# A change to a kernel

A Trainium2 kernel in raw Bass. Each change is traced through the code before it is run; then its result is given, and at the end why.

## The inputs

The reference program's inputs, by name, type and shape:

~~~text
x: float32 [8, 512, 512]
ctx_768: float32 [8, 512, 384]
L0_xattn_Wv: float32 [256, 512]
L0_xattn_bv: float32 [256]
L0_xattn_Wt: float32 [256, 384]
L0_xattn_bt: float32 [256]
L0_ffn_w1: float32 [2048, 512]
L0_ffn_conv_w: float32 [2048, 1, 3]
L0_ffn_conv_b: float32 [2048]
L0_ffn_w2: float32 [512, 2048]
L1_xattn_w_q: float32 [512, 512]
L1_xattn_b_q: float32 [512]
L1_xattn_w_k: float32 [384, 512]
L1_xattn_b_k: float32 [512]
L1_xattn_w_v: float32 [384, 512]
L1_xattn_b_v: float32 [512]
L1_xattn_w_o: float32 [512, 512]
L1_xattn_b_o: float32 [512]
L1_ffn_W_r: float32 [512, 512]
L1_ffn_W_k: float32 [512, 512]
L1_ffn_W_v: float32 [512, 512]
L1_ffn_mu_r: float32 [512]
L1_ffn_mu_k: float32 [512]
~~~

## The kernel

This version passes the check below. Parts that the changes do not touch are left out, as marked.

~~~python
from contextlib import ExitStack
import numpy as np
import concourse.bass as bass
from concourse import mybir
F32 = mybir.dt.float32
F16 = mybir.dt.float16
BF16 = mybir.dt.bfloat16
ALU = mybir.AluOpType
ACT = mybir.ActivationFunctionType
AX = mybir.AxisListType
P = 128
B, S, D = 8, 512, 512
DC, H0, F = 384, 256, 2048
NH, DH = 16, 32
TT = S // P
KD, KC, KH, KF = D // P, DC // P, H0 // P, F // P
# ... lines 17 to 19 left out
ROUND = 1.5 * 2.0 ** 23
WS = 64.0
# ... lines 22 to 24 left out
    def __init__(self, sem, per, by=1, credited=None):
        self.sem, self.per, self.by = sem, per, by
# ... lines 27 to 30 left out
    def wait(self, eng, b, k):
        n = self.count(b, k)
        if isinstance(n, int) and n <= 1:
            return
        eng.wait_ge(self.sem, n)
        if not isinstance(n, int) and eng.engine in (mybir.EngineType.Pool, mybir.EngineType.DVE, mybir.EngineType.SP):
            eng.nop(nofuse=True)
def program(nc, x_d, ctx_d, wv_d, bv_d, wt_d, bt_d, w1_d, cw_d, cb_d, w2_d,
            wq_d, bq_d, wk_d, bk_d, wvv_d, bvv_d, wo_d, bo_d, wr_d, wkk_d, wvo_d, mur_d, muk_d, out_d):
    with ExitStack() as ctx:
        X = ctx.enter_context(nc.sbuf_tensor("X", [P, B * TT * D], F32))
        ident = ctx.enter_context(nc.sbuf_tensor("ident", [P, P], F32))
        ones = ctx.enter_context(nc.sbuf_tensor("ones", [P, P], F32))
        mhalf = ctx.enter_context(nc.sbuf_tensor("mhalf", [P, TT], F32))
# ... lines 45 to 52 stand in the diff
                   mu=sm("mu", [P, 2 * KD]), omu=sm("omu", [P, 2 * KD]))
        rows_of = lambda x, lo, hi: x[:, lo * S:hi * S].rearrange("p (c s) -> p c s", s=S)
        zz, cx = env["zz"], env["cx"]
        env.update(rows_of=rows_of, zh=rows_of(zz, 0, KD), zl=rows_of(zz, KD, 2 * KD),
                   cf=cx[:, 0:2 * KC * S].bitcast(F32).rearrange("p (c s) -> p c s", s=S),
# ... lines 58 to 66 stand in the diff
    with nc.Block() as block:
        @block.sync
        def _(e):
            for t in tallies:
                e.sem_inc(t.sem, 1 + (t.per * t.by if t in done else 0))
def norm_tools(env, a, sem, tally, load=None, parts=False):
    nc, X, tile = env["nc"], env["X"], env["tile"]
    st, mv, ve, rstd, z = a["st"], a["mv"], a["ve"], a["rstd"], a["z"]
    s_st, s_mv, s_ve, s_rstd, s_z, s_T = (tally(n, per) for n, per in
                                          (("st", TT), ("mv", TT), ("ve", 1), ("rstd", 1), ("z", TT), ("T", KD)))
    def stats(e, b, q):
        if load is not None and q == 0:
            load.wait(e, b, 1)
        e.bn_stats(st[:, q, :], tile(b, q)).then_inc(s_st.sem, 1)
    def moments(e, b):
        for q in range(TT):
            s_st.wait(e, b, q + 1)
            e.bn_aggr(mv[:, q, :], st[:, q, :]).then_inc(s_mv.sem, 1)
    def normalise(e, b, tiles=range(TT)):
# ... lines 86 to 101 left out
        e.tensor_tensor(rstd[:, :], ve[:, :], env["mhalf"][:, :], ALU.pow).then_inc(s_rstd.sem, 1)
    def chunk(e, b, c, bank, src=None):
        for q in range(TT):
            last = e.transpose(bank[:, q * P:(q + 1) * P], (src or z)[:, q, c * P:(c + 1) * P], env["ident"][:, :])
        last.then_inc(s_T.sem, 1)
    def tensor(e, b, T, free, ready=None, src=None):
# ... lines 108 to 114 left out
def load_split(items, s_raw, s_hi, s_lo):
    def sync(e, which=range(len(items))):
        for n in which:
            src, stage, hi, lo = items[n]
            e.dma_start(stage.rearrange("p (c n) -> p c n", n=src.shape[2]), src).then_inc(s_raw[n], 16)
    def scalar(e, which=range(len(items))):
        for n in which:
            src, stage, hi, lo = items[n]
            e.wait_ge(s_raw[n], 16)
            e.activation(hi, stage, ACT.Copy, scale=WS).then_inc(s_hi, 1)
    def vector(e, which=range(len(items))):
        for n in which:
            src, stage, hi, lo = items[n]
            e.wait_ge(s_hi, n + 1)
            e.scalar_tensor_tensor(lo, stage, WS, hi, ALU.mult, ALU.subtract).then_inc(s_lo, 1)
    return sync, scalar, vector
# ... lines 131 to 137 stand in the diff
        sem = lambda n: ctx.enter_context(nc.semaphore("a_" + n))
        a = dict(st=sb("st", [P, TT, 6]), mv=sb("mv", [P, TT, 2]), ve=sb("ve", [P, TT]), rstd=sb("rstd", [P, TT]),
                 z=env["z"])
        zh, zl, cf, ch, cl = (env[k] for k in ("zh", "zl", "cf", "ch", "cl"))
# ... lines 142 to 178 stand in the diff
            e.dma_start(X[:, 0:TT * D].rearrange("p (q d) -> p q d", d=D),
                        x_d[0:S, :].rearrange("(q p) d -> p q d", p=P)).then_inc(s_x.sem, 16)
            e.dma_start(cf[:, :, :], ctx_d[0:DC, :].rearrange("(c p) s -> p c s", p=P)).then_inc(s_cf.sem, 16)
            ws(e)
            e.dma_start(bias[:, 0:KH], bv_d).then_inc(s_bias, 16)
            e.dma_start(bias[:, KH:2 * KH], bt_d).then_inc(s_bias, 16)
            def body(b):
                s_x.wait(e, b, 0)
                e.dma_start(X[:, bass.ds(b * (TT * D), TT * D)].rearrange("p (q d) -> p q d", d=D),
                            x_d[bass.ds(b * S, S), :].rearrange("(q p) d -> p q d", p=P)).then_inc(s_x.sem, 16)
                s_cl.wait(e, b, 0)
                e.dma_start(cf[:, :, :], ctx_d[bass.ds(b * DC, DC), :].rearrange("(c p) s -> p c s", p=P))\
                    .then_inc(s_cf.sem, 16)
            batches(e, 1, B, body)
        @block.gpsimd
        def _(e):
            e.memset(ident[:, :], 0.0).then_inc(s_const, 1)
            e.memset(ones[:, :], 1.0).then_inc(s_const, 1)
            e.memset(env["mhalf"][:, :], -0.5).then_inc(s_const, 1)
# ... lines 198 to 203 stand in the diff
            def split(b, i):
# ... lines 205 to 209 left out
            def add(b):
                for q in range(TT):
                    s_y.wait(e, b, q + 1)
                    e.tensor_tensor(tile(b, q), tile(b, q), y[:, q % 2, :], ALU.add).then_inc(s_add.sem, 1)
            def centre(b):
                s_rstd.wait(e, b, 1)
# ... lines 216 to 221 stand in the diff
            def step(b, last):
                split(b, 0)
                split(b, 1)
                if not last:
                    ln_p(e, b + 1)
                    centre(b + 1)
                split(b, 2)
# ... lines 229 to 235 stand in the diff
            def high(b, c):
                s_proj.wait(e, b, 0)
                s_T.wait(e, b, c + 1)
                e.activation(zh[:, c, :], T[c][:, :], ACT.Copy).then_inc(s_zh.sem, 1)
# ... lines 240 to 252 left out
            def normalised(b, q):
                s_nmr.wait(e, b, 2)
                s_T.wait(e, b, 0)
                e.activation(z[:, q, :], tile(b, q), ACT.Identity, bias=nmr[:, q:q + 1], scale=rstd[:, q:q + 1])\
                    .then_inc(s_z.sem, 1)
# ... lines 258 to 265 left out
            def root_v(b):
                s_norm.wait(e, b, 2)
                e.activation(nv[:, :], NV[:, 0:TT], ACT.Sqrt).then_inc(s_root.sem, 1)
# ... lines 269 to 271 left out
            for c in range(KD):
# ... lines 273 to 281 stand in the diff
                root_t(b)
                if not last:
# ... lines 284 to 295 stand in the diff
            def low(b, c):
# ... lines 297 to 307 stand in the diff
                e.reciprocal(NT[:, :], nt[:, :]).then_inc(s_rec.sem, 1)
                s_root.wait(e, b, 2)
                e.reciprocal(rv[:, :], nv[:, :]).then_inc(s_rec.sem, 1)
# ... lines 311 to 326 left out
            for c in range(KD):
                low(0, c)
# ... lines 329 to 335 stand in the diff
                weigh(b, 0)
                weigh(b, 1)
                weight(b, 2)
# ... lines 339 to 347 stand in the diff
            e.wait_ge(s_const, 4)
# ... lines 349 to 366 left out
            def norms_t(b):
                s_w.wait(e, b, 0)
                s_sq.wait(e, b, KH)
                for m in range(KH):
                    last = e.matmul(NT[:, :], ones[:, :], sq[:, KH + m, :], start=(m == 0), stop=(m == KH - 1))
                last.then_inc(s_norm.sem, 1)
# ... lines 373 to 378 stand in the diff
                                        start=(m == 0), stop=(m == KH - 1))
                if tiles[-1] == TT - 1:
                    last.then_inc(s_norm.sem, 1)
            def dots(b, q):
                s_pl.wait(e, b, 2 * KH)
                s_y.wait(e, b, 0)
                for m in range(KH):
                    rows = slice(q * P, (q + 1) * P)
                    e.matmul(DB[q][:, :], ph[:, m, rows], ph[:, KH + m, :], start=(m == 0), stop=False)
# ... lines 388 to 418 stand in the diff
        sb = lambda n, shape, dt=F32: ctx.enter_context(nc.sbuf_tensor("f_" + n, shape, dt))
# ... lines 420 to 432 stand in the diff
        zz, wq, wkv, cf, ch = (env[k] for k in ("zz", "wq", "wkv", "cf", "ch"))
        zh = lambda odd, c: (zz, wq)[odd][:, c * S:(c + 1) * S]
        zl = lambda odd, c: (zz, wq)[odd][:, (KD + c) * S:(KD + c + 1) * S]
        raw_q = w1q[:, 0:2 * KD * D].bitcast(F32)
# ... lines 437 to 445 stand in the diff
        NY, NTP = 4, 3
        ORDER = tuple(range(NG, KF)) + tuple(range(NG))
# ... lines 448 to 450 left out
        GROUPS = ((0, NG), (NG, 14), (14, KF))
        SHIFT = 1536.0
# ... lines 453 to 466 stand in the diff
                                                 (("aT", 1), ("am2", 3), ("rs2", 1), ("bc", 1), ("s2b", 1)))
        s_u, s_gq = tally("u", KF), tally("gq", KF - len(BY_ACT))
# ... lines 469 to 475 stand in the diff
        nact = lambda r: sum(i < r for i in BY_ACT)
        hb = lambda odd, j: HB[(j + odd) % NHB][:, :]
        first_bank = lambda c: banks[3 - c % 2]
# ... lines 479 to 492 left out
        def steps(e, step):
            step(0, 0, False, False, True, True)
            step(1, 1, True, False, True, True)
            with e.Fori(1, B // 2 - 1) as pair:
                step(pair * 2, 0, True, True, True, True)
# ... lines 498 to 521 stand in the diff
                if r == 0:
                    s_s2b.wait(e, b, 1)
                o = g(odd, ORDER[r])
                e.tensor_tensor(o, o, s2b[:, :], ALU.mult).then_inc(s_u.sem, 1)
# ... lines 526 to 530 left out
            def centre(b):
                s_rstd.wait(e, b, 1)
                e.tensor_tensor(nmr[:, :], mv[:, :, 0], rstd[:, :], ALU.mult).then_inc(s_nmr.sem, 1)
                s_nmr.wait(e, b, 1)
                e.tensor_scalar(nmr[:, :], nmr[:, :], -1.0, None, ALU.mult).then_inc(s_nmr.sem, 1)
            def step(b, odd, has_a, has_c, ahead, ahead2, extra=False):
                for j in range(KF):
                    if has_c:
                        for r in in_step(lambda r: SCALED[r] - KF, j):
                            scaled(b - 2, odd, r)
                    if has_a:
                        for r in in_step(lambda r: SCALED[r], j):
                            scaled(b - 1, 1 - odd, r)
                    if ahead2 and j == 9:
# ... lines 545 to 552 stand in the diff
            for r in (12, 13, 14, 15):
                scaled(B - 2, 0, r)
        @block.scalar
        def _(e):
            def high(b, odd, c, bank):
                s_h.wait(e, b - 1, 0)
                s_T.wait(e, b, c + 1)
                e.activation(zh(odd, c), bank[:, :], ACT.Copy).then_inc(s_zh.sem, 1)
            def middle(b, odd, j):
                s_g.wait(e, b, j - NY + 1)
                s_h.wait(e, b, j + 1)
                e.activation(y[j % NY], hb(odd, j), ACT.Identity, bias=cb[:, j:j + 1],
                             scale=cwm[:, 3 * j + 1:3 * j + 2]).then_inc(s_y.sem, 1)
# ... lines 566 to 581 left out
            def rescaled(b, q):
                s_am.wait(e, b, 3)
                e.activation(z[:, q, :], z[:, q, :], ACT.Identity, scale=s1[:, q:q + 1], bias=round_c[:, 0:1])\
                    .then_inc(s_r1.sem, 1)
            def normalised(b, q):
                s_nmr.wait(e, b, 2)
                s_T.wait(e, b, 0)
                e.activation(z[:, q, :], tile(b, q), ACT.Identity, bias=nmr[:, q:q + 1], scale=rstd[:, q:q + 1])\
                    .then_inc(s_z.sem, 1)
            def spread_out(b):
# ... lines 592 to 601 stand in the diff
                for j in range(KF):
# ... lines 603 to 616 left out
                        spread_out(b - 1)
# ... lines 618 to 626 stand in the diff
                    late_by = 0 if has_a else 2
                    if ahead and j - late_by in (4, 5):
                        rescaled(b + 1, 2 * (j - late_by - 4))
                        rescaled(b + 1, 2 * (j - late_by - 4) + 1)
# ... lines 631 to 658 stand in the diff
            spread_out(B - 1)
            for r in range(KF):
# ... lines 661 to 691 stand in the diff
                s_am.wait(e, b, 1)
                e.tensor_scalar(rs1[:, :], am[:, :], 1e-5, 1.0 / 127.0, ALU.max, ALU.mult).then_inc(s_am.sem, 1)
                s_am.wait(e, b, 2)
                e.reciprocal(s1[:, :], rs1[:, :]).then_inc(s_am.sem, 1)
            def rescale(b, q):
                s_r1.wait(e, b, q + 1)
                e.tensor_scalar(z[:, q, :], z[:, q, :], ROUND, rs1[:, q:q + 1], ALU.subtract, ALU.mult)\
                    .then_inc(s_r2.sem, 1)
            def low(b, odd, c, bank):
                s_zh.wait(e, b, c + 1)
                e.tensor_tensor(zl(odd, c), bank[:, :], zh(odd, c), ALU.subtract).then_inc(s_zl.sem, 1)
# ... lines 703 to 745 left out
            def step(b, odd, has_a, has_c, ahead, ahead2, extra=False):
                for j in range(KF):
# ... lines 748 to 752 left out
                    if has_a:
                        for r in in_step(dve_step, j):
# ... lines 755 to 761 stand in the diff
                        largest(b - 1, 1 - odd, 2)
# ... lines 763 to 779 left out
                    if ahead2:
                        for q in in_step(lambda q: (4, 5, 6, 6)[q] if q < TT else -1, j):
                            stats(e, b + 2, q)
# ... lines 783 to 805 stand in the diff
            whole(B - 2, 0, 15)
# ... lines 807 to 811 left out
            for r in range(KF):
                o = g(1, ORDER[r])
# ... lines 814 to 820 stand in the diff
        @block.tensor
        def _(e):
# ... lines 823 to 859 left out
            def transposed(b, c, has_c, extra):
                if c == 0:
                    (s_z if extra else s_r2).wait(e, b, TT)
                    s_s2b.wait(e, b - 1, 0)
                elif has_c:
                    s_res.wait(e, b - 3, c)
                chunk(e, b, c, zbank(c))
            def step(b, odd, has_a, has_c, ahead, ahead2, extra=False):
                for j in range(KF):
# ... lines 869 to 872 left out
                    if has_a:
# ... lines 874 to 880 stand in the diff
                                            start=(i == 0), stop=(i == KF - 1))
# ... lines 882 to 901 stand in the diff
# ... lines 902 to 910 left out
def softmax_attention(env, ctx_d, bq_d, bk_d, wv_d, bv_d, wo_d, bo_d, wr_d, wkk_d, mur_d, muk_d):
    nc, X, tile, banks, ident, ones = (env[k] for k in ("nc", "X", "tile", "banks", "ident", "ones"))
# ... lines 913 to 929 left out
    with ExitStack() as ctx:
        sb = lambda n, shape, dt=F32: ctx.enter_context(nc.sbuf_tensor("s_" + n, shape, dt))
        sem = lambda n: ctx.enter_context(nc.semaphore("s_" + n))
        credited = []
        tally = lambda n, per, by=1: Tally(sem(n), per, by, credited)
        z = sb("z", [P, TT, D])
        a = dict(st=sb("st", [P, TT, 6]), mv=sb("mv", [P, TT, 2]), ve=sb("ve", [P, TT]), rstd=sb("rstd", [P, TT]),
                 z=z)
        zz, cx, wq, wkv, mu, omu = (env[k] for k in ("zz", "cx", "wq", "wkv", "mu", "omu"))
        rows_of, zh, zl, cf, ch, cl = (env[k] for k in ("rows_of", "zh", "zl", "cf", "ch", "cl"))
# ... lines 940 to 959 left out
        s_hi, s_lo, s_b, s_c = (sem(n) for n in ("hi", "lo", "b", "c"))
        s_raw = [sem(f"raw{i}") for i in range(4)]
        s_cf = tally("cf", 1, 16)
        s_zh, s_zl, s_ch, s_cl = tally("zh", KD), tally("zl", KD), tally("ch", KC), tally("cl", 1)
# ... lines 964 to 974 left out
        begun = len(credited)
        s_part, s_xf, s_xh, s_xl = (tally(n, 2 * KD) for n in ("part", "xf", "xh", "xl"))
        norm_env = dict(env, tile=lambda b, q: tile(0 if isinstance(b, int) and b == B else b, q))
        stats, moments, normalise, ln_p, chunk, ln_t, s_T, s_z, s_rstd = norm_tools(norm_env, a, sem, tally, parts=True)
        es = E[:, :, :].rearrange("p u s -> p (u s)")
        ws, wa, wvec = load_split([(d.rearrange("(c p) n -> p c n", p=P), st[:, o:o + k * D], wh[n][:, :], wl[n][:, :])
                                   for n, k, d, st, o in (("v", KC, wv_d, es, 0), ("o", KD, wo_d, es, KD * D))],
                                  s_raw, s_hi, s_lo)
        def group(b, m, ahead):
            return (b, m + ahead) if m + ahead < NG else (b + 1, m + ahead - NG)
        def steps(step, e, unrolled=False):
# ... lines 986 to 1050 left out
            def low(b, m, w):
                s_sh[(m - 1) % NG][w].wait(e, b, NSH if m else 0)
                s_qkh.wait(e, b, 2 * m + w + 1)
                e.tensor_tensor(qkl[:, w, :], qkf[:, :], qkh[:, w, :], ALU.subtract).then_inc(s_qkl.sem, 1)
# ... lines 1055 to 1116 left out
            def high(b, c, bank):
                s_p.wait(e, b, -1)
                s_T.wait(e, b, c + 1)
                e.activation(zh[:, c, :], bank[:, :], ACT.Copy).then_inc(s_zh.sem, 1)
# ... lines 1121 to 1247 left out
            def low(b, c, bank):
                s_zh.wait(e, b, c + 1)
                e.tensor_tensor(zl[:, c, :], bank[:, :], zh[:, c, :], ALU.subtract)\
                    .then_inc(s_zl.sem, 1)
# ... lines 1252 to 1403 left out
            def transposed(b, c, end=False):
                if c == 0:
                    s_z.wait(e, b, TT)
                take(7)
                chunk(e, b, c, R7)
                reader[7] = (s_zh if end else s_zl, b, c + 1)
# ... lines 1410 to 1482 left out
def channel_mix(env, wvo_d, out_d):
    nc, X, tile, banks, ident = (env[k] for k in ("nc", "X", "tile", "banks", "ident"))
    with ExitStack() as ctx:
        sb = lambda n, shape, dt=F32: ctx.enter_context(nc.sbuf_tensor("m_" + n, shape, dt))
        sem = lambda n: ctx.enter_context(nc.semaphore("m_" + n))
        credited = []
        tally = lambda n, per, by=1: Tally(sem(n), per, by, credited)
        a = dict(st=sb("st", [P, TT, 6]), mv=sb("mv", [P, TT, 2]), ve=sb("ve", [P, TT]), rstd=sb("rstd", [P, TT]),
                 z=sb("z", [P, TT, D]))
        zz, cx, wq, wkv, mu, omu = (env[k] for k in ("zz", "cx", "wq", "wkv", "mu", "omu"))
        stage = sb("stage", [P, KD * D])
# ... lines 1494 to 1501 left out
        T, KB, RB, VB = banks[0:2], banks[2:4], banks[4:6], banks[6:8]
        s_hi, s_lo = sem("hi"), sem("lo")
        s_raw = [sem("raw")]
# ... lines 1505 to 1510 left out
        ln_v, ln_p, ln_t, s_T, s_z = norm_tools(env, a, sem, tally)
        ws, wa, wvec = load_split([(wvo_d.rearrange("(c p) n -> p c n", p=P), stage[:, :], wh[2], wl[2])], s_raw, s_hi, s_lo)
# ... lines 1513 to 1537 left out
            def step(b, last):
                if not last:
                    ln_p(e, b + 1)
                squared(b)
                if not last:
                    mixed(b + 1)
# ... lines 1544 to 1548 left out
            def transposed(b):
                s_xf.wait(e, b, 0)
                for c in range(KD):
                    s_T.wait(e, b, c + 1)
                    e.activation(zf[:, c, 1:S + 1], T[c % 2][:, :], ACT.Copy).then_inc(s_zf.sem, 1)
# ... lines 1554 to 1662 left out
            def step(b, last, first=False):
                keys(b)
                if not last:
                    ln_t(e, b + 1, T, s_zf)
                gates(b)
                if first:
                    e.wait_ge(s_lo, 1)
                values(b)
# ... lines 1671 to 1707 left out
~~~

## The check

Each version is built for the chip and then run in the instruction-level simulator with its race detector on. The run must end, and the outputs must be finite and agree with the reference within bounds. A version can fail by a data race, a semaphore race, a deadlock, NaN or inf, wrong values, a read of memory that it has not written, or a refusal by the build. The simulator fills memory that was never written with NaN and refuses most reads of bytes that still belong to an earlier tile.

## Change 1, to the kernel above

~~~diff
--- before.py
+++ after.py
@@ -45,8 +45,7 @@
         banks = [ctx.enter_context(nc.psum_tensor(f"bank{i}", [P, 512], F32)) for i in range(8)]
         def tile(b, q):
             return X[:, bass.ds(b * (TT * D) + q * D, D)]
-        wsum = ctx.enter_context(nc.sbuf_tensor("wsum", [P, 2 * B], F32))
-        env = dict(nc=nc, wsum=wsum, X=X, ident=ident, ones=ones, mhalf=mhalf, banks=banks, tile=tile)
+        env = dict(nc=nc, X=X, ident=ident, ones=ones, mhalf=mhalf, banks=banks, tile=tile)
         sm = lambda n, shape, dt=F32: ctx.enter_context(nc.sbuf_tensor("sm_" + n, shape, dt))
         env.update(zz=sm("zz", [P, 2 * KD * (S + 1)], F16), cx=sm("cx", [P, 4 * KD * S], F16),
                    wq=sm("wq", [P, 2 * KD * D], F16), wkv=sm("wkv", [P, 4 * KC * D], F16),
@@ -58,9 +57,22 @@
                    ch=rows_of(cx, 2 * KC, 3 * KC), cl=rows_of(cx, 3 * KC, 4 * KC),
                    z=env["wkv"][:, 0:2 * TT * D].bitcast(F32).rearrange("p (q d) -> p q d", d=D))
         with ExitStack() as ffn:
-            raw = [ffn.enter_context(nc.sbuf_tensor(n, [P, KD * F], F32)) for n in ("w1raw", "w2raw")]
-            cosine_attention(env, x_d, ctx_d, wv_d, bv_d, wt_d, bt_d, raw, w1_d, w2_d)
-            ternary_ffn(env, raw, w1_d, cw_d, cb_d, w2_d, ctx_d, wq_d, wk_d)
+            raw = [ffn.enter_context(nc.sbuf_tensor(n, [P, k], F32))
+                   for n, k in (("w1raw", KD * F + 4 * KH * S), ("w2raw", KD * F))]
+            fm = lambda n, shape, dt=F32: ffn.enter_context(nc.sbuf_tensor("f_" + n, shape, dt))
+            env.update(w1q=raw[0][:, 0:KD * F // 2].bitcast(F16), cb=fm("cb", [P, KF]), cwm=fm("cwm", [P, 3 * KF]),
+                       am=fm("am", [P, TT]), s1=fm("s1", [P, TT]), rs1=fm("rs1", [P, TT]),
+                       wm=fm("wm", [P, 2]), wr=fm("wr", [P, 2]), nround=fm("nround", [P, 1]), round_c=fm("round", [P, 1]))
+            f_sem = lambda n: ffn.enter_context(nc.semaphore("f_" + n))
+            f_credited = []
+            f_tally = lambda n, per: Tally(f_sem(n), per, 1, f_credited)
+            env.update(f=dict(st=fm("st", [P, TT, 6]), mv=fm("mv", [P, TT, 2]), ve=fm("ve", [P, TT]),
+                              rstd=fm("rstd", [P, TT]), z=env["z"]),
+                       f_am=f_tally("am", 3), f_r1=f_tally("r1", TT), f_r2=f_tally("r2", TT), f_credited=f_credited)
+            f_tile = lambda b, q: tile(0 if isinstance(b, int) and b == B else b, q)
+            env.update(f_norm=norm_tools(dict(env, tile=f_tile), env["f"], f_sem, f_tally, parts=True))
+            cosine_attention(env, x_d, ctx_d, wv_d, bv_d, wt_d, bt_d, raw, w1_d, w2_d, cw_d, cb_d)
+            ternary_ffn(env, raw, w2_d, ctx_d, wq_d, wk_d)
         softmax_attention(env, ctx_d, bq_d, bk_d, wvv_d, bvv_d, wo_d, bo_d, wr_d, wkk_d, mur_d, muk_d)
         channel_mix(env, wvo_d, out_d)
 def credit(nc, tallies, done=()):
@@ -131,7 +143,7 @@
 def batches(eng, first, last, body):
     with eng.Fori(first, last) as b:
         body(b)
-def cosine_attention(env, x_d, ctx_d, wv_d, bv_d, wt_d, bt_d, raw, w1_d, w2_d):
+def cosine_attention(env, x_d, ctx_d, wv_d, bv_d, wt_d, bt_d, raw, w1_d, w2_d, cw_d, cb_d):
     nc, X, tile, banks, ident, ones = (env[k] for k in ("nc", "X", "tile", "banks", "ident", "ones"))
     with ExitStack() as ctx:
         sb = lambda n, shape, dt=F32: ctx.enter_context(nc.sbuf_tensor("a_" + n, shape, dt))
@@ -142,37 +154,47 @@
         wvh, wvl = sb("wvh", [P, KD * H0], F16), sb("wvl", [P, KD * H0], F16)
         wth, wtl = sb("wth", [P, KC * H0], F16), sb("wtl", [P, KC * H0], F16)
         bias = sb("bias", [P, 2 * KH])
-        pf, sq = sb("pf", [P, 2 * KH, S]), sb("sq", [P, 2 * KH, S])
+        stage = raw[0][:, KD * F:]
+        pf, sq = (stage[:, k * 2 * KH * S:(k + 1) * 2 * KH * S].rearrange("p (m s) -> p m s", s=S) for k in range(2))
         ph, pl = (env["rows_of"](env["wq"], k * 2 * KH, (k + 1) * 2 * KH) for k in range(2))
         nt, nmr = sb("nt", [P, S]), sb("nmr", [P, TT])
         nv, rv = sb("nv", [P, TT]), sb("rv", [P, TT])
         w, y = sb("w", [P, 2, S]), sb("y", [P, 2, S])
         z, mv, rstd = a["z"], a["mv"], a["rstd"]
+        cw = sb("cw", [P, 3 * KF])
+        am, s1, rs1, s_am, s_r1, s_r2 = (env[k] for k in ("am", "s1", "rs1", "f_am", "f_r1", "f_r2"))
+        cb, cwm, wm, wr, w1q, nround, round_c = (env[k] for k in ("cb", "cwm", "wm", "wr", "w1q", "nround", "round_c"))
+        PARTS = (4, 8)
+        wsum, totals = sb("wsum", [P, sum(PARTS)]), sb("total", [P, 2])
+        SUMS = {0: ((0, 0),), 1: ((0, 1), (1, 0), (1, 1)), 2: ((0, 2), (0, 3)), 3: ((1, 2),), 4: ((1, 3),), 5: ((1, 4),),
+                6: ((1, 5),), B - 1: ((1, 6), (1, 7))}
+        QUANT, STATS_AT = {3: 0, 4: 1, 5: 2, 6: 3}, 1
         T, PB, NT, NV, DB = banks[0:2] + banks[6:8], banks[2:4], banks[4], banks[5], banks[6:8] + banks[2:4]
         credited = []
         tally = lambda n, per, by=1: Tally(sem(n), per, by, credited)
         s_x, s_cf = tally("x", 1, 16), tally("cf", 1, 16)
         s_hi, s_lo, s_bias, s_const, s_ws = (sem(n) for n in ("hi", "lo", "bias", "const", "ws"))
-        s_raw, s_next = [sem(f"raw{i}") for i in range(2)], [sem(f"next{i}") for i in range(2)]
+        s_raw, LOADED = [sem(f"raw{i}") for i in range(2)], (64, 32)
         s_zh, s_zl = tally("zh", KD), tally("zl", KD)
         s_ch, s_cl = tally("ch", 1), tally("cl", 1)
         s_proj, s_pf, s_sq = tally("proj", 2 * KH), tally("pf", 2 * KH), tally("sq", 2 * KH)
         s_ph, s_pl = tally("ph", 2 * KH), tally("pl", 2 * KH)
         s_norm, s_root, s_rec = tally("norm", 2), tally("root", 2), tally("rec", 2)
         s_nmr = tally("nmr", 2)
+        s_wp, s_wm, s_wt = (sem(n) for n in ("wp", "wm", "wt"))
         s_dot, s_w, s_y, s_add = tally("dot", TT), tally("w", TT), tally("y", TT), tally("add", TT)
         order = [*range(KH, 2 * KH), *range(KH)]
         stats, moments, normalise, ln_p, chunk, ln_t, s_T, s_z, s_rstd = norm_tools(env, a, sem, tally, s_x, parts=True)
-        stage = pf[:, :, :].rearrange("p m s -> p (m s)")
+        f_stats, f_moments, f_normalise, f_ln_p, f_chunk, _, f_T, f_z, f_rstd = \
+            env["f_norm"]
         ws, wa, wvec = load_split([
             (wv_d.rearrange("(c p) n -> p c n", p=P), stage[:, 0:KD * H0], wvh[:, :], wvl[:, :]),
             (wt_d.rearrange("(c p) n -> p c n", p=P), stage[:, KD * H0:(KD + KC) * H0], wth[:, :], wtl[:, :])],
             s_raw, s_hi, s_lo)
         def steps(e, step):
-            step(0, False)
-            batches(e, 1, B - 1, lambda b: step(b, False))
-            step(B - 1, True)
-        credit(nc, credited)
+            for b in range(B):
+                step(b, b == B - 1)
+        credit(nc, [*credited, *env["f_credited"]])
         block = ctx.enter_context(nc.Block())
         @block.sync
         def _(e):
@@ -198,6 +220,8 @@
             e.wait_ge(s_const, 3)
             e.affine_select(out=ident[:, :], in_=ident[:, :], compare_op=ALU.not_equal, fill=1.0,
                             base=0, pattern=[[-1, P]], channel_multiplier=1).then_inc(s_const, 1)
+            e.memset(nround[:, :], -ROUND).then_inc(s_const, 1)
+            e.memset(round_c[:, :], ROUND).then_inc(s_const, 1)
             def context(b):
                 s_ch.wait(e, b, 1)
                 e.tensor_tensor(cl[:, :, :], cf[:, :, :], ch[:, :, :], ALU.subtract).then_inc(s_cl.sem, 1)
@@ -216,6 +240,10 @@
                 e.tensor_tensor(nmr[:, :], mv[:, :, 0], rstd[:, :], ALU.mult).then_inc(s_nmr.sem, 1)
                 s_nmr.wait(e, b, 1)
                 e.tensor_scalar(nmr[:, :], nmr[:, :], -1.0, None, ALU.mult).then_inc(s_nmr.sem, 1)
+            def rescale(q):
+                s_r1.wait(e, 0, q + 1)
+                e.tensor_scalar(z[:, q, :], z[:, q, :], ROUND, rs1[:, q:q + 1], ALU.subtract, ALU.mult)\
+                    .then_inc(s_r2.sem, 1)
             ln_p(e, 0)
             centre(0)
             context(0)
@@ -229,7 +257,12 @@
                 split(b, 3)
                 if not last:
                     context(b + 1)
+                else:
+                    for q in range(TT):
+                        rescale(q)
                 add(b)
+                if b == STATS_AT:
+                    f_ln_p(e, 0)
             steps(e, step)
         @block.scalar
         def _(e):
@@ -273,9 +306,24 @@
                 high(0, c)
             context(0)
             e.wait_ge(s_bias, 32)
+            def rescaled(q):
+                s_am.wait(e, 0, 3)
+                e.activation(z[:, q, :], z[:, q, :], ACT.Identity, scale=s1[:, q:q + 1], bias=round_c[:, 0:1])\
+                    .then_inc(s_r1.sem, 1)
+            def settled(i):
+                e.wait_ge(s_wt, 2 * (i + 1))
+                piece = slice(i * F, (i + 1) * F)
+                e.activation(w1q[:, piece], raw[0][:, piece], ACT.Identity, bias=nround[:, 0:1])
+            def high_f(c):
+                s_proj.wait(e, B, 0)
+                f_T.wait(e, 0, c + 1)
+                e.activation(zh[:, c, :], T[c][:, :], ACT.Copy).then_inc(s_zh.sem, 1)
+            e.wait_ge(s_const, 6)
             for n, (r, src) in enumerate(zip(raw, (w1_d, w2_d))):
-                e.dma_start(r[:, :].rearrange("p (c n) -> p c n", n=src.shape[1]),
-                            src.rearrange("(c p) n -> p c n", p=P)).then_inc(s_next[n], 16)
+                e.dma_start(r[:, 0:KD * F].rearrange("p (c n) -> p c n", n=src.shape[1]),
+                            src.rearrange("(c p) n -> p c n", p=P)).then_inc(s_raw[n], 16)
+            e.dma_start(cw[:, :], cw_d).then_inc(s_raw[0], 16)
+            e.dma_start(cb[:, :], cb_d).then_inc(s_raw[0], 16)
             def step(b, last):
                 for i in range(2 * KH):
                     project(b, i)
@@ -284,12 +332,22 @@
                     context(b + 1)
                     normalised(b + 1, 0)
                     normalised(b + 1, 1)
+                else:
+                    rescaled(0)
+                    rescaled(1)
                 root_v(b)
                 if not last:
                     normalised(b + 1, 2)
                     normalised(b + 1, 3)
+                    if b in QUANT:
+                        settled(QUANT[b])
                     for c in range(KD):
                         high(b + 1, c)
+                else:
+                    rescaled(2)
+                    rescaled(3)
+                    for c in range(KD):
+                        high_f(c)
             steps(e, step)
         @block.vector
         def _(e):
@@ -297,11 +355,39 @@
                 s_zh.wait(e, b, c + 1)
                 e.tensor_tensor(zl[:, c, :], T[c][:, :], zh[:, c, :], ALU.subtract).then_inc(s_zl.sem, 1)
             def weights(b):
-                n = KD * F // B
-                for i, r in enumerate(raw):
-                    e.wait_ge(s_next[i], 16)
-                    e.tensor_reduce(env["wsum"][:, bass.ds(b * 2 + i, 1)], r[:, bass.ds(b * n, n)], AX.X, ALU.add,
+                for i, k in SUMS[b]:
+                    n = KD * F // PARTS[i]
+                    e.wait_ge(s_raw[i], LOADED[i])
+                    e.tensor_reduce(wsum[:, i * PARTS[0] + k:i * PARTS[0] + k + 1], raw[i][:, k * n:(k + 1) * n], AX.X, ALU.add,
                                     apply_absolute_value=True).then_inc(s_ws, 1)
+            def total(i):
+                e.wait_ge(s_ws, PARTS[0] + 2 if i == 0 else sum(PARTS) + 1)
+                lo = i * PARTS[0]
+                e.tensor_reduce(totals[:, i:i + 1], wsum[:, lo:lo + PARTS[i]], AX.X, ALU.add).then_inc(s_ws, 1)
+            def weight_scale(i):
+                e.wait_ge(s_wp, i + 1)
+                e.tensor_scalar(wm[:, i:i + 1], NV[:, 8 + i:9 + i], 1.0 / (F * D), 1e-5, ALU.mult, ALU.max).then_inc(s_wm, 1)
+                e.wait_ge(s_wm, 2 * i + 1)
+                e.reciprocal(wr[:, i:i + 1], wm[:, i:i + 1]).then_inc(s_wm, 1)
+                e.wait_ge(s_wm, 2 * i + 2)
+            def conv_scales():
+                e.tensor_scalar(cwm[:, :], cw[:, :], wm[:, 0:1], None, ALU.mult)
+            def quantised(i):
+                piece = raw[0][:, i * F:(i + 1) * F]
+                e.wait_ge(s_ws, PARTS[0] + 2)
+                e.tensor_scalar(piece, piece, wr[:, 0:1], 1.0, ALU.mult, ALU.min).then_inc(s_wt, 1)
+                e.wait_ge(s_wt, 2 * i + 1)
+                e.tensor_scalar(piece, piece, -1.0, ROUND, ALU.max, ALU.add).then_inc(s_wt, 1)
+            def token_scales():
+                f_z.wait(e, 0, TT)
+                e.tensor_reduce(am[:, :], z[:, :, :], AX.X, ALU.max, apply_absolute_value=True).then_inc(s_am.sem, 1)
+                s_am.wait(e, 0, 1)
+                e.tensor_scalar(rs1[:, :], am[:, :], 1e-5, 1.0 / 127.0, ALU.max, ALU.mult).then_inc(s_am.sem, 1)
+                s_am.wait(e, 0, 2)
+                e.reciprocal(s1[:, :], rs1[:, :]).then_inc(s_am.sem, 1)
+            def low_f(c):
+                s_zh.wait(e, B, c + 1)
+                e.tensor_tensor(zl[:, c, :], T[c][:, :], zh[:, c, :], ALU.subtract).then_inc(s_zl.sem, 1)
             def reciprocals(b):
                 s_w.wait(e, b, 0)
                 s_root.wait(e, b, 1)
@@ -329,7 +415,20 @@
             def step(b, last):
                 if not last:
                     tokens(b + 1)
+                else:
+                    s_T.wait(e, b, KD)
+                    f_normalise(e, 0)
+                    token_scales()
+                if b in QUANT:
+                    if QUANT[b] == 0:
+                        weight_scale(0)
+                        conv_scales()
+                    quantised(QUANT[b])
                 weights(b)
+                if b == 2:
+                    total(0)
+                if last:
+                    total(1)
                 reciprocals(b)
                 weight(b, 0)
                 weight(b, 1)
@@ -339,9 +438,18 @@
                 weight(b, 3)
                 weigh(b, 2)
                 weigh(b, 3)
-                if not last:
-                    for c in range(KD):
+                for c in range(KD):
+                    if not last:
                         low(b + 1, c)
+                    else:
+                        low_f(c)
+                if b == STATS_AT:
+                    s_add.wait(e, 0, TT)
+                    for q in range(TT):
+                        f_stats(e, 0, q)
+                    f_moments(e, 0)
+                if last:
+                    weight_scale(1)
             steps(e, step)
         @block.tensor
         def _(e):
@@ -373,6 +481,8 @@
             def norms_v(b, tiles):
                 if tiles[0] == 0:
                     s_sq.wait(e, b, 2 * KH)
+                    if b == 3:
+                        e.wait_ge(s_wm, 1)
                 for q in tiles:
                     for m in range(KH):
                         last = e.matmul(NV[:, q:q + 1], sq[:, m, q * P:(q + 1) * P], ones[:, 0:1],
@@ -388,31 +498,41 @@
                     e.matmul(DB[q][:, :], ph[:, m, rows], pl[:, KH + m, :], start=False, stop=False)
                     last = e.matmul(DB[q][:, :], pl[:, m, rows], ph[:, KH + m, :], start=False, stop=(m == KH - 1))
                 last.then_inc(s_dot.sem, 1)
+            def total(i):
+                e.wait_ge(s_ws, sum(PARTS) + 2 if i else PARTS[0] + 3)
+                s_root.wait(e, B - 1 if i else 2, 2)
+                e.matmul(NV[:, 8 + i:9 + i], ones[:, :], totals[:, i:i + 1], start=True, stop=True).then_inc(s_wp, 1)
             def transposed(b, c, prev=None):
                 if c == 0:
-                    s_z.wait(e, b, TT)
+                    if b == B:
+                        s_r2.wait(e, 0, TT)
+                    else:
+                        s_z.wait(e, b, TT)
                 if prev is not None and c < 2:
                     s_zl.wait(e, prev, c + 1)
                 if prev is not None and c >= 2:
                     s_y.wait(e, prev, c - 1)
-                chunk(e, b, c, T[c])
+                (f_chunk if b == B else chunk)(e, 0 if b == B else b, c, T[c])
             for c in range(KD):
                 transposed(0, c)
             e.wait_ge(s_lo, 2)
             def step(b, last):
                 for i in range(2 * KH):
                     project(b, i)
+                    if b == 3 and i == 0:
+                        total(0)
                 norms_t(b)
                 norms_v(b, (0, 1))
                 dots(b, 0)
                 norms_v(b, (2, 3))
                 for q in range(1, TT):
                     dots(b, q)
-                if not last:
-                    for c in range(KD):
-                        transposed(b + 1, c, b)
+                if last:
+                    total(1)
+                for c in range(KD):
+                    transposed(b + 1, c, b)
             steps(e, step)
-def ternary_ffn(env, raw, w1_d, cw_d, cb_d, w2_d, ctx_d, wq_d, wk_d):
+def ternary_ffn(env, raw, w2_d, ctx_d, wq_d, wk_d):
     nc, X, banks, ident, ones = (env[k] for k in ("nc", "X", "banks", "ident", "ones"))
     tile = lambda b, q: env["tile"](0 if isinstance(b, int) and b == B else b, q)
     with ExitStack() as ctx:
@@ -420,13 +540,13 @@
         sem = lambda n: ctx.enter_context(nc.semaphore("f_" + n))
         credited = []
         tally = lambda n, per, by=1: Tally(sem(n), per, by, credited)
-        a = dict(st=sb("st", [P, TT, 6]), mv=sb("mv", [P, TT, 2]), ve=sb("ve", [P, TT]), rstd=sb("rstd", [P, TT]),
-                 z=env["z"])
-        z, mv, rstd = a["z"], a["mv"], a["rstd"]
-        w1q, w2q = sb("w1q", [P, KD * F], F16), sb("w2q", [P, KF * D], F16)
+        z, mv, rstd = (env["f"][k] for k in ("z", "mv", "rstd"))
+        am, s1, rs1, s_am, s_r1, s_r2 = (env[k] for k in ("am", "s1", "rs1", "f_am", "f_r1", "f_r2"))
+        w1q, cb, cwm, wm, wr, nround, round_c = (env[k] for k in ("w1q", "cb", "cwm", "wm", "wr", "nround", "round_c"))
+        w2q = sb("w2q", [P, KF * D], F16)
         w1raw, w2raw = raw
         NG, NQ = 8, 8
-        pairs = w1raw[:, :].rearrange("p (j s i) -> p j s i", s=S, i=2)
+        pairs = w1raw[:, KD * F // 2:].rearrange("p (j s i) -> p j s i", s=S, i=2)
         gq = w2raw[:, 0:NQ * S].rearrange("p (j s) -> p j s", s=S)
         whole16 = w2raw[:, 0:NQ * S].bitcast(F16).rearrange("p (j s t) -> p j s t", s=S, t=2)
         others = w2raw[:, NQ * S:].rearrange("p (j s i) -> p j s i", s=S, i=2)
@@ -437,9 +557,7 @@
         raw_k = w1q[:, 2 * KD * D:2 * (KD + KC) * D].bitcast(F32)
         next_h = (wq[:, 0:KD * D], wkv[:, 0:KC * D])
         next_l = (wq[:, KD * D:2 * KD * D], wkv[:, KC * D:2 * KC * D])
-        cw, cwm, cb = sb("cw", [P, 3 * KF]), sb("cwm", [P, 3 * KF]), sb("cb", [P, KF])
         nmr = sb("nmr", [P, TT])
-        am, s1, rs1 = sb("am", [P, TT]), sb("s1", [P, TT]), sb("rs1", [P, TT])
         am2, q2, s2, rs2 = sb("am2", [P, TT]), sb("q2", [P, TT]), sb("s2", [P, TT]), sb("rs2", [P, 2, TT])
         slot32 = lambda x, k: env[x][:, 2 * k * S:2 * (k + 1) * S].bitcast(F32)
         part, top, s2b = slot32("cx", 2), slot32("cx", 6), slot32("cx", 7)
@@ -453,14 +571,12 @@
         RAISE = ROUND + 0x6600
         y = [slot32("wkv", 4), slot32("wkv", 5), slot32("cx", 0), slot32("cx", 1)]
         t = env["cx"][:, 2 * KC * S:4 * KC * S].bitcast(F32).rearrange("p (n s) -> p n s", s=S)
-        wsum, wm, wr = sb("wsum", [P, 2]), sb("wm", [P, 2]), sb("wr", [P, 2])
-        nround, round_c, shift = sb("nround", [P, 1]), sb("round", [P, 1]), sb("shift", [P, 1])
+        shift = sb("shift", [P, 1])
         ident16, nshift, w2sum = sb("ident16", [P, P], F16), sb("nshift", [P, P], F16), sb("w2sum", [P, D], F16)
         HB, AB, OB = banks[0:3], banks[3], banks[4:8]
         NHB = len(HB)
-        s_wd, s_ws, s_wp, s_wm, s_wt, s_wq, s_c = (sem(n) for n in ("wd", "ws", "wp", "wm", "wt", "wq", "c"))
+        s_wd, s_ws, s_wt, s_wq, s_c = (sem(n) for n in ("wd", "ws", "wt", "wq", "c"))
         s_zh, s_zl = tally("zh", KD), tally("zl", KD)
-        s_am, s_r1, s_r2 = tally("am", 3), tally("r1", TT), tally("r2", TT)
         s_h, s_y, s_c1, s_g = (tally(n, KF) for n in ("h", "y", "c1", "g"))
         s_t, s_c3, s_pk = tally("t", KF), tally("c3", KF), tally("pk", 2 * len(GROUPS) - 1)
         s_aT, s_am2, s_rs2, s_bc, s_s2b = (tally(n, k) for n, k in
@@ -469,7 +585,7 @@
         s_nmr, s_ga = tally("nmr", 2), tally("ga", len(BY_ACT))
         s_l2, s_res = tally("l2", KF + TT - 1), tally("res", TT)
         s_tm = sem("tm")
-        stats, moments, normalise, ln_p, chunk, ln_t, s_T, s_z, s_rstd = norm_tools(dict(env, tile=tile), a, sem, tally, parts=True)
+        stats, moments, normalise, ln_p, chunk, ln_t, s_T, s_z, s_rstd = env["f_norm"]
         def g(odd, j):
             return (others if odd and j < NG else pairs)[:, j // 2, :, j % 2]
         on_act = lambda r: r in BY_ACT
@@ -498,24 +614,19 @@
                 step(pair * 2 + 1, 1, True, True, True, True)
             step(B - 2, 0, True, True, True, True)
             step(B - 1, 1, True, True, False, False, True)
-        credit(nc, credited)
+        credit(nc, credited, [s_nmr, s_zh, s_zl])
         block = ctx.enter_context(nc.Block())
         @block.sync
         def _(e):
-            e.dma_start(cw[:, :], cw_d).then_inc(s_wd, 16)
-            e.dma_start(cb[:, :], cb_d).then_inc(s_wd, 16)
-            e.wait_ge(s_wd, 32)
             s_h.wait(e, B - 1, KF)
             for r, d in ((raw_q, wq_d), (raw_k, wk_d)):
                 e.dma_start(r.rearrange("p (c n) -> p c n", n=D), d.rearrange("(c p) n -> p c n", p=P)).then_inc(s_wd, 16)
-            e.wait_ge(s_wd, 64)
+            e.wait_ge(s_wd, 32)
             s_g.wait(e, B - 1, KF)
             s_pk.wait(e, B - 1, s_pk.per)
             e.dma_start(cf, ctx_d[0:DC, :].rearrange("(c p) s -> p c s", p=P)).then_inc(s_wd, 16)
         @block.gpsimd
         def _(e):
-            e.memset(nround[:, :], -ROUND).then_inc(s_c, 1)
-            e.memset(round_c[:, :], ROUND).then_inc(s_c, 1)
             e.memset(shift[:, :], RAISE).then_inc(s_c, 1)
             e.memset(nshift[:, :], -SHIFT).then_inc(s_c, 1)
             def scaled(b, odd, r):
@@ -545,8 +656,6 @@
                         ln_p(e, b + 2)
                         centre(b + 2)
                     tap(b, odd, j)
-            ln_p(e, 0)
-            centre(0)
             ln_p(e, 1)
             centre(1)
             steps(e, step)
@@ -592,10 +701,9 @@
                 s_u.wait(e, b, 0)
                 s_bc.wait(e, b, 1)
                 e.activation(s2b[:, :], AB[:, :], ACT.Copy).then_inc(s_s2b.sem, 1)
-            def settled(n, i):
-                e.wait_ge(s_wt, 2 * (KD * n + i + 1))
-                r, q = ((w1raw, w1q), (w2raw, w2q))[n]
-                last = e.activation(q[:, i * F:(i + 1) * F], r[:, i * F:(i + 1) * F], ACT.Identity, bias=nround[:, 0:1])
+            def settled(i):
+                e.wait_ge(s_wt, 2 * (i + 1))
+                last = e.activation(w2q[:, i * F:(i + 1) * F], w2raw[:, i * F:(i + 1) * F], ACT.Identity, bias=nround[:, 0:1])
                 if i == KD - 1:
                     last.then_inc(s_wq, 1)
             def step(b, odd, has_a, has_c, ahead, ahead2, extra=False):
@@ -618,9 +726,9 @@
                     if not has_a and j < TT:
                         normalised(1, j)
                     if not has_a and j in (4, 6, 8, 10):
-                        settled(1, j // 2 - 2)
+                        settled(j // 2 - 2)
                     if has_a and not has_c and j == 1:
-                        e.wait_ge(s_ws, 2)
+                        e.wait_ge(s_ws, 1)
                         e.activation(w2sum[:, :], AB[:, :], ACT.Copy).then_inc(s_wq, 1)
                     if ahead2 and j >= 12:
                         normalised(b + 2, j - 12)
@@ -631,28 +739,14 @@
                     if ahead or extra:
                         for c in in_step(lambda c: (10, 11, 11, 12)[c] if c < KD else -1, j):
                             high(b + 1, 1 - odd, c, zbank(c))
-            e.wait_ge(s_c, 4)
+            e.wait_ge(s_c, 2)
             e.activation(ident16[:, :], ident[:, :], ACT.Copy).then_inc(s_c, 1)
-            for q in range(TT):
-                normalised(0, q)
-            settled(0, 0)
-            for q in range(TT):
-                rescaled(0, q)
-            settled(0, 1)
-            high(0, 0, 0, first_bank(0))
-            high(0, 0, 1, first_bank(1))
-            settled(0, 2)
-            high(0, 0, 2, first_bank(2))
-            high(0, 0, 3, first_bank(3))
-            settled(0, 3)
-            e.wait_ge(s_wm, 4)
-            e.wait_ge(s_wq, 1)
             steps(e, step)
             silu(B - 1, 1, KF - 2, True)
             silu(B - 1, 1, KF - 1, True)
             for r in (10, 11, 12, 14):
                 whole(B - 2, 0, r)
-            e.wait_ge(s_wd, 64)
+            e.wait_ge(s_wd, 32)
             s_T.wait(e, B, KD)
             for n, r in enumerate((raw_q, raw_k)):
                 e.activation(next_h[n], r, ACT.Copy, scale=WS).then_inc(s_wq, 1)
@@ -661,31 +755,18 @@
                 e.wait_ge(s_tm, r + 1)
                 slot(e, B - 1, r)
                 e.activation(gq[:, r % NQ, :], g(1, ORDER[r]), ACT.Identity, bias=shift[:, 0:1]).then_inc(s_ga.sem, 1)
-            e.wait_ge(s_wd, 80)
+            e.wait_ge(s_wd, 48)
             s_c3.wait(e, B - 1, KF)
             e.activation(ch, cf, ACT.Copy).then_inc(s_wq, 1)
         @block.vector
         def _(e):
-            def weight_scales():
-                e.tensor_reduce(wsum[:, :], env["wsum"][:, :].rearrange("p (b i) -> p i b", i=2), AX.X, ALU.add)\
-                    .then_inc(s_ws, 1)
-                e.wait_ge(s_wp, 1)
-                e.tensor_scalar(wm[:, :], HB[0][:, 0:2], 1.0 / (F * D), 1e-5, ALU.mult, ALU.max).then_inc(s_wm, 1)
-                e.wait_ge(s_wm, 1)
-                e.reciprocal(wr[:, :], wm[:, :]).then_inc(s_wm, 1)
-                e.wait_ge(s_wm, 2)
-                e.wait_ge(s_wd, 32)
-                e.tensor_scalar(cwm[:, :], cw[:, :], wm[:, 0:1], None, ALU.mult).then_inc(s_wm, 2)
-            def ratio(n, i):
-                piece = raw[n][:, i * F:(i + 1) * F]
-                e.tensor_scalar(piece, piece, wr[:, n:n + 1], 1.0, ALU.mult, ALU.min).then_inc(s_wt, 1)
-            def ternary(n, i):
-                piece = raw[n][:, i * F:(i + 1) * F]
-                e.wait_ge(s_wt, 2 * (KD * n + i) + 1)
+            def ratio(i):
+                piece = w2raw[:, i * F:(i + 1) * F]
+                e.tensor_scalar(piece, piece, wr[:, 1:2], 1.0, ALU.mult, ALU.min).then_inc(s_wt, 1)
+            def ternary(i):
+                piece = w2raw[:, i * F:(i + 1) * F]
+                e.wait_ge(s_wt, 2 * i + 1)
                 e.tensor_scalar(piece, piece, -1.0, ROUND, ALU.max, ALU.add).then_inc(s_wt, 1)
-            def quantised(n, i):
-                ratio(n, i)
-                ternary(n, i)
             def token_scales(b):
                 s_z.wait(e, b, TT)
                 e.tensor_reduce(am[:, :], z[:, :, :], AX.X, ALU.max, apply_absolute_value=True).then_inc(s_am.sem, 1)
@@ -755,7 +836,7 @@
                             if not on_act(r):
                                 whole(b - 1, 1 - odd, r)
                     if not has_a and j < 2 * KD:
-                        (ternary if j % 2 else ratio)(1, j // 2)
+                        (ternary if j % 2 else ratio)(j // 2)
                     if ahead and j == (0 if has_a else 3):
                         token_scales(b + 1)
                     if has_a and j == 1:
@@ -783,23 +864,8 @@
                         if j == 7:
                             moments(e, b + 2)
             for q in range(TT):
-                stats(e, 0, q)
-            moments(e, 0)
-            weight_scales()
-            quantised(0, 0)
-            quantised(0, 1)
-            token_scales(0)
-            quantised(0, 2)
-            for q in range(TT):
-                rescale(0, q)
-            quantised(0, 3)
-            for c in range(KD):
-                low(0, 0, c, first_bank(c))
-            for q in range(TT):
                 stats(e, 1, q)
             moments(e, 1)
-            e.wait_ge(s_wm, 4)
-            e.wait_ge(s_wq, 1)
             steps(e, step)
             largest(B - 1, 1, 2)
             whole(B - 2, 0, 13)
@@ -814,7 +880,7 @@
                 e.tensor_tensor(o, o, s2b[:, :], ALU.mult).then_inc(s_tm, 1)
             s_T.wait(e, B, KD)
             for n, r in enumerate((raw_q, raw_k)):
-                e.wait_ge(s_wq, 4 + n)
+                e.wait_ge(s_wq, 3 + n)
                 e.scalar_tensor_tensor(next_l[n], r, WS, next_h[n], ALU.mult, ALU.subtract).then_inc(s_tm, 1)
             for q in range(TT):
                 residual(B - 1, 1, q)
@@ -874,7 +940,7 @@
                         for r in in_step(lambda r: SECOND[r], j):
                             linear2(b - 1, r, ahead or extra)
                     if not has_a and j == 15:
-                        e.wait_ge(s_wq, 2)
+                        e.wait_ge(s_wq, 1)
                         s_zl.wait(e, b + 1, 1)
                         for i in range(KF):
                             last = e.matmul(AB[:, :], ident16[:, :], w2q[:, i * D:(i + 1) * D],
@@ -882,20 +948,13 @@
                         last.then_inc(s_ws, 1)
                     if has_a and j == 4:
                         if not has_c:
-                            e.wait_ge(s_wq, 3)
+                            e.wait_ge(s_wq, 2)
                         maxima(b - 1)
                     if has_a and j == 7:
                         spread(b - 1)
                     if ahead or extra:
                         for c in in_step(lambda c: (10, 11, 12, 12)[c] if c < KD else -1, j):
                             transposed(b + 1, c, has_c, extra)
-            e.wait_ge(s_ws, 1)
-            e.matmul(HB[0][:, 0:2], ones[:, :], wsum[:, :], start=True, stop=True).then_inc(s_wp, 1)
-            s_r2.wait(e, 0, TT)
-            for c in range(KD):
-                s_zl.wait(e, 0, max(c - 1, 0))
-                chunk(e, 0, c, first_bank(c))
-            e.wait_ge(s_wq, 1)
             steps(e, step)
             for r in range(1, 13):
                 linear2(B - 2, r)
~~~

### Trace

1. The hunks in order.
- Program: `wsum` leaves env. `w1raw` grows to 12288 columns. `w1q` becomes its first 4096 columns as F16. The small FFN tensors, their tallies and norm tools are made before both phases.
- Attention set-up: `pf` and `sq` become views of columns 8192 to 12287. `PARTS`, `SUMS` and `QUANT` are added, the batch loop is unrolled, and `f_credited` is credited here.
- Pool: two more memsets on `s_const`, `rescale` in the last step, `f_ln_p(e, 0)` at b = 1.
- ACT: `cw` and `cb` loads, `settled`, `rescaled`, `high_f`.
- DVE: sums, totals, weight scales, quantisation, FFN statistics, `token_scales`, `low_f`.
- PE: `total` into NV column 8 or 9 (bank 5), transposes for "batch 8".
- FFN: the whole prologue for token batch 0 and w1 goes; counts on `s_wd`, `s_wq`, `s_ws`, `s_c` are renumbered.

2. Space is near the limit, so it is added up in bytes. X 65536, ident and ones 1024, mhalf 16, zz 8208, cx 16384, wq 8192, wkv 12288, mu and omu 64 make 111712. The raws are 49152 + 32768, giving 193632. The `fm` tensors are 488, giving 194120. The attention's own: statistics 160, weights 4096 + 3072, bias 16, nt 2048, nmr/nv/rv 48, w and y 8192, cw 192, wsum and total 56, which is 17880. The total is 212000. The Trainium skill's SBUF page gives about 208 KiB, 212992 bytes. The old FFN phase's printed tensors already came to about 212404, so the old peak was higher. The new FFN phase: 194120 plus w2q 16384 and about 1640 more, near 212140. It fits.

3. Views. `pairs = w1raw[:, KD * F // 2:]` has 8192 columns, 8 × 512 × 2. It overlaps neither `w1q` (columns 0 to 4095) nor needs the raw weights, since all four pieces are settled by b = 6. The staged loads use 1792 columns of the 2048 in `pf`; the w1 DMA ends at column 8191. These do not meet.

4. Load counts. `s_raw[0]`: 16 from staging, then w1, cw and cb reach 64; `s_raw[1]` reaches 32. `LOADED = (64, 32)` asks for the full sum, so no partial completion of a DMA can satisfy it. The new DMAs come from ACT, which is also the engine that waits for 16 in `scalar`; its call stands in unprinted lines ahead of the unchanged ones.

5. `s_ws` by hand. b = 0: 1; b = 1: 4; b = 2: 6, then `total(0)` waits 4 + 2 = 6 and makes 7. PE waits 7. b = 3 to 6: 8, 9, 10, 11; b = 7: 13. `total(1)` waits 13 and makes 14, which PE awaits. All increments are DVE's, a strict FIFO. Part indices 0 to 3 and 0 to 7 each appear once.

6. Can bank 5 collide, or can a start flag spoil an open group? `total(0)` runs after `project(3, 0)` and behind `s_root.wait(e, 2, 2)`, so ACT's read of NV for batch 2 is over and no group is open. DVE reads NV column 8 after `s_wp` ≥ 1, and `if b == 3: e.wait_ge(s_wm, 1)` holds PE's next NV write until that read has completed. `total(1)` waits for `s_root` of batch 7, after all of `norms_v`. Bank 5 is closed in both cases.

7. Deadlock at b = 3? DVE waits in `weight_scale(0)` for PE's `total(0)`, which needs `project(3, 0)`; that needs Pool's `cl` for batch 3, made in Pool's step 2, and the `y` that DVE finished in step 2. PE's wait on `s_wm` needs DVE only after that. No cycle.

8. In-place narrowing. `settled(0)` reads fp32 columns 0 to 2047 and writes fp16 over columns 0 to 1023. Output k lies at byte 2k, input k at byte 4k, so a write only lands on inputs no later than k. `settled(1)` writes columns 1024 to 2047, read by `settled(0)`, but only behind `s_wt` 4, which DVE raises after it has waited for ACT's `high(4, c)`, issued behind `settled(0)`; `settled(2)` writes 2048 to 3071, read by `settled(1)`, and is ordered in the same way. `s_wt` values 2, 4, 6, 8 order DVE's quantised pieces before them, and DVE never returns to an old piece. The sums over w1 end at b = 2, before the first quantisation at b = 3.

9. FFN statistics of batch 0 at b = 1. DVE waits `s_add.wait(e, 0, TT)`, so the tile has its residual. Pool reaches `f_ln_p(e, 0)` after `add(1)` and waits for moments whose Pool needs, `add(0)` among them, all stand before it in Pool's queue. It advances.

10. The last step and `z`. DVE overwrites `z` only after `s_T.wait(e, b, KD)` for b = 7, so PE has read batch 7. The body of `normalise` is left out, so its own waits are unseen. ACT's `rescaled` follows `s_am` 3, Pool's `rescale` follows `s_r1`, PE follows `s_r2` 4. The operands are SBUF, so Pool may read them.

11. Does that chain cycle with `add(7)`, which now stands behind `rescale`? `rescaled(2)` comes after `root_v(7)`, which needs `norms_v(7)`, which comes after `dots(7, 0)`, which needs Pool's four splits; these precede the rescales. DVE's later `weigh` may wait for `add`, but PE's transposes c = 2, 3 need only the first two `s_y`. ACT puts both rescales before `high_f`. The chain ends.

12. T banks and `zh`. `high_f` waits `s_proj` for batch 8, start count, so every projection has finished reading zh and zl; `low_f` follows `s_zh`. Banks 0 and 1 wait for `s_zl` of batch 7, banks 6 and 7 for `s_y`, as DB[0] and DB[1] require.

13. FFN counters. Batch 0 no longer increments the local `s_nmr`, `s_zh`, `s_zl`; `credit(nc, credited, [s_nmr, s_zh, s_zl])` adds a batch to each. The shared tallies got theirs in the attention: `f_z`, `f_T`, `s_r1` and `s_r2` 4 each, `s_am` 3. They are credited once only.

14. Removed waits. `s_wm` 4 guarded cwm and wr, now written in the earlier block. `s_wq`: w2 is 1, w2sum 2, raw_q 3, raw_k 4, matching `3 + n`. `s_wd` gives 32 and 48. `s_c` has 2 memsets before ident16; any waiter in unprinted lines cannot be judged. `s_const` 6 covers round_c and nround before ACT uses them; PE's wait for 4 still means affine_select, since Pool issues the new memsets later.

15. Nothing printed breaks. The riskiest new access is the reuse of NV for the weight totals, closed by `e.wait_ge(s_wm, 1)` and the `s_root` waits; next is the in-place fp16 write. Remaining doubt lies in left-out bodies and the tight space. The forecast is a pass.

Verdict before the run: it passes the check (chance of passing: 82 in 100).

### Result

The version passed the check. It also gave the right result on a Trainium2 chip.

## Why change 1 passed

A near version failed with a data race:

~~~text
PsumBankConflict: PSUM bank conflict (core 0): PE WRITE(bank5) and the earlier DVE READ(bank5) both use PSUM bank 5, partitions 0-31, and nothing orders them: the earlier instruction is DVE instruction #104 and engine PE is only synchronized with DVE instructions through #95.
Prior Instruction I-1073 : DVE TensorScalarPtr wait:S[a_wp]>=1 out=[dt.float32@f_wm_set:[[2, 128], [1, 1]]] in=[dt.float32@bank5_set+8:[[512, 128], [1, 1]], 0.00000095367431640625, 0.00001] op0=AluOpType.mult reverse0=False op1=AluOpType.max reverse1=False apply_transpose=False is_tensor_scalar_addr=False is_scalar_tensor_tensor=False is_tensor_tensor_scan=False negate_second_output=False  update:S[a_wm]++1
[cut]
~~~

From that version to this one (the hunks that bear on the fault; 17 others are left out):

~~~diff
--- before.py
+++ after.py
@@ -366,5 +372,4 @@
                 e.wait_ge(s_wm, 2 * i + 2)
             def conv_scales():
-                e.wait_ge(s_wd, 32)
                 e.tensor_scalar(cwm[:, :], cw[:, :], wm[:, 0:1], None, ALU.mult)
             def quantised(i):
@@ -477,4 +482,6 @@
                 if tiles[0] == 0:
                     s_sq.wait(e, b, 2 * KH)
+                    if b == 3:
+                        e.wait_ge(s_wm, 1)
                 for q in tiles:
                     for m in range(KH):
~~~

The riskiest place is bank 5. `total(i)` writes `NV[:, 8 + i:9 + i]`, DVE's `weight_scale` reads that column, and `norms_v` writes columns 0 to 3 of the same bank. Different columns do not help: the message reports a conflict per bank and partitions, "PSUM bank 5, partitions 0-31", and the Trainium skill's PSUM page says that two engines on one bank and quadrant collide whatever the address.

The near version's DVE instruction is I-1073. It waits on `S[a_wp]>=1`, reads `bank5_set+8` and writes `f_wm_set`, so it is `weight_scale(0)`. PE was synchronised with DVE only through #95, and this read is #104. The PE write is not named; likely it is the first matmul of `norms_v` at batch 3, the next bank 5 write after `total(0)`.

This version adds `if b == 3:` with `e.wait_ge(s_wm, 1)` at the head of `norms_v`. I-1073 itself raises `a_wm`, so PE cannot write until the read is complete.

Change 1 also has `s_root.wait(e, B - 1 if i else 2, 2)` before the total's matmul, a line that is not among the printed hunks between the two versions; it orders the matmul after ACT's `Sqrt` read of `NV[:, 0:TT]`. The message shows no fault there; what happens without that line alone is not run. After `total(1)` the attention has no further write to bank 5.

The trace in hindsight. The forecast was right. Step 6 decided it: it named the hold on `s_wm`, the line around bank 5 that the printed hunks show to differ, and the `s_root` waits. The recount agrees: `s_ws` reaches 6, 7, 13 and 14, the loads reach 64 and 32, and the two phases take 212000 and 212140 bytes.

Step 14 explains the wait for 4 by issue order alone; the count holds because each Q7 core finishes its share of one Pool instruction before starting the next. Steps 10 and 14 left open the body of `normalise` and the `s_c` waiters in left-out lines. The pass settles both doubts for the check, as it does the space; the separate chip run gave the right result.

To carry over. When a change puts a small extra result into a PSUM bank that a later matmul reuses, check that the other engine's read of it is awaited before TensorE's next write to that bank, even at other columns.
